# A change to a kernel

A Trainium2 kernel in raw Bass. Each change is traced through the code before it is run; then its result is given, and at the end why.

## The inputs

From the reference program:

~~~python
kernel_name = 'mk_decoder_preln_d1_seqx_r4_a1b0ee'
~~~

The reference program's inputs, by name, type and shape:

~~~text
x: float32 [4, 1024, 256]
ctx_1024: float32 [4, 64, 256]
L0_attn_W_in: float32 [256, 1024]
L0_attn_dw_kernel: float32 [4, 512]
L0_attn_pw_kernel: float32 [512, 512]
L0_attn_conv_bias: float32 [512]
L0_attn_W_x: float32 [512, 32]
L0_attn_W_dt: float32 [16, 512]
L0_attn_b_dt: float32 [512]
L0_attn_A_log: float32 [512, 8]
L0_attn_D: float32 [512]
L0_attn_W_out: float32 [512, 256]
L0_xattn_Wq: float32 [256, 1024]
L0_xattn_Wk: float32 [256, 1024]
L0_xattn_Wv: float32 [256, 1024]
L0_xattn_Wo: float32 [1024, 256]
L0_xattn_bo: float32 [256]
L0_ffn_wr: float32 [256, 8]
L0_ffn_br: float32 [8]
L0_ffn_w1: float32 [8, 256, 1024]
L0_ffn_b1: float32 [8, 1024]
L0_ffn_w2: float32 [8, 1024, 256]
L0_ffn_b2: float32 [8, 256]
~~~

## The kernel

This version passes the check below. Parts that the changes do not touch are left out, as marked.

~~~python
import concourse.bass as bass
from concourse import mybir
from contextlib import ExitStack
F32 = mybir.dt.float32
I32 = mybir.dt.int32
U32 = mybir.dt.uint32
BF16 = mybir.dt.bfloat16
ALU = mybir.AluOpType
ACT = mybir.ActivationFunctionType
AX = mybir.AxisListType
P = 128
B, S, D = 4, 1024, 256
DI, NS, KC, R = 512, 8, 4, 16
H, DH, M = 16, 64, 64
E, F = 8, 1024
EPS = 1e-5
T = 512
NC = B * S // T
TJ = T // P
KD = D // P
MB = DI // P
HC = H * DH // P
# ... lines 23 to 26 left out
RING = 4
# ... lines 28 to 37 left out
class Carver:
    def __init__(self, arena):
        self.arena, self.at = arena, 0
    def __call__(self, *shape):
# ... lines 42 to 44 left out
        part = self.arena[:, self.at:self.at + n]
        self.at += n
# ... lines 47 to 52 left out
def decoder_layer(nc, x, ctx_in, W_in, dwk, pwk, cbias, W_x, W_dt, b_dt, A_log, D_skip, W_out,
# ... lines 54 to 60 left out
    u_dram = dram("u_dram", (B, P, HC * D))
    bc_dram = dram("bc_dram", (2, 2 * NS, T))
# ... lines 63 to 96 left out
class Weights:
    LOADS = 11 + MB
    def __init__(self, sb, arrived, first_arrived):
# ... lines 100 to 105 left out
        self.taps = sb("taps", [P, MB, KC])
# ... lines 107 to 132 left out
def sequence_part(nc, sem, sb, arena, passed, ident, eps_col, scores_all, bank, pair_a, pair_b, x_t, weights,
# ... lines 134 to 138 left out
    u_sb = sb("u_att", [P, HC, D])
    part = Carver(arena)
    xa = part(TJ, D)
    xnT = part(2, KD, T)
    xp = part(MB, KC - 1 + T)
    cv = part(MB, T)
    delta = part(2, MB, T)
    u = part(MB, T)
    xc = part(MB, T)
    zg = part(MB, T)
    y_d = part(MB, T)
    y_g = part(MB, T)
    ring = part(RING, 2, T)
    dA = part(2, MB, T)
    hb = part(2, MB, T)
    xd = sb("xd", [R + 2 * NS, T])
    halo_cols = sb("halo_cols", [P, MB, KC - 1])
# ... lines 156 to 160 left out
    probsT = sb("probsT", [P, HC, P])
# ... lines 162 to 188 left out
    LN_DVE = 2 * TJ + 5
# ... lines 190 to 204 left out
    halo, conv = sem("halo"), sem("conv")
    xc_ready, zg_ready = sem("xc_ready"), sem("zg_ready")
    softplus_act, delta_ready, u_ready = sem("softplus_act"), sem("delta_ready"), sem("u_ready")
    bc_stored, ring_in = sem("bc_stored"), [sem(f"ring_in{s}") for s in range(RING)]
# ... lines 209 to 222 left out
    CONV = MB * KC + 1
# ... lines 224 to 230 left out
    def mm_dt(f):
        return mm_pw(f) + MB
    def mm_tr(g):
        return 0 if isinstance(g, int) and g == 0 else MM * g - MB
    def mm_x(g):
        return mm_tr(g) + KD
    TB = TJ + 1 + KD + 1
    def tb_less(a, before_last, last):
        return {NC - 2: before_last, NC - 1: last}.get(a, 0) if isinstance(a, int) else 0
    def tb_bc(f):
        return f if isinstance(f, int) and f < 2 else TB * (f - 2) + 2 + TJ
    def tb_ln2(a, j):
        return TB * a + 2 + j - tb_less(a, 0, 1)
    def tb_ln3(a, i):
        return TB * a + 3 + TJ + i - tb_less(a, 1, 2)
    def pa_out(c):
        return (1 + TJ) * c
    def pa_scores(a, j):
        return (1 + TJ) * a + 1 + j
    def schedule(eng, step):
        step(-2, -1, True, False, False, False, True)
        step(-1, -1, False, False, False, True, True)
        step(0, 0, True, True, False, True, True)
        with eng.Fori(0, B - 2) as b:
            step(2 * b + 1, b, False, True, True, True, True)
            step(2 * b + 2, b + 1, True, True, True, True, True)
        step(NC - 3, NC // 2 - 2, False, True, True, True, True)
        step(NC - 2, NC // 2 - 1, True, True, True, True, False)
        step(NC - 1, NC // 2 - 1, False, True, True, False, False)
        step(NC, NC // 2, True, False, True, False, False)
    def gu_use(pair, what=0):
        return KD + 5 * pair + what
    def at(c, iteration):
        return isinstance(c, int) and c == iteration
    def load_pair(eng, pair):
        s = pair % 2
        for w, src in enumerate((Wq, Wk, Wv)):
            eng.dma_start(pair_w[:, s, w].rearrange("p (k n) -> p k n", k=KD),
                          src[:, pair * P:(pair + 1) * P].rearrange("(k p) n -> p k n", p=P)
                          ).then_inc(pair_w_in[s], 16)
        eng.dma_start(pair_w[:, s, 3], Wo[pair * P:(pair + 1) * P, :]).then_inc(pair_w_in[s], 16)
    with nc.Block() as block:
        @block.sync
        def _(sp):
            def store_pair(pair):
                s = pair % 2
                sp.wait_ge(gu_free, gu_use(pair, 3) + 1)
                for k in range(KD):
                    sp.dma_start(g_dram.rearrange("b p (k n) -> p b k n", k=KD)[:, :, k, pair * P:(pair + 1) * P],
                                 g_out[:, s].rearrange("p (b k n) -> p b k n", b=B, k=KD)[:, :, k]
                                 ).then_inc(g_stored[s], 16)
                sp.wait_ge(gu_free, gu_use(pair, 4) + 1)
                sp.dma_start(u_dram.rearrange("b p (c d) -> p b c d", c=HC)[:, :, pair],
                             u_out[s].rearrange("p (b d) -> p b d", b=B)).then_inc(u_stored[s], 16)
                if pair + 2 < HC:
                    load_pair(sp, pair + 2)
            def load_ring(c, n, par):
                wait_apart(sp, ch_ready, NS * c + n - RING + 1, passed[0])
                src = bc_dram[par].rearrange("(g n) t -> g n t", n=NS)[:, n, :]
                sp.dma_start(ring[:, n % RING], src.partition_broadcast(P)).then_inc(ring_in[n % RING], 16)
            def step(c, half, starts, scan, att, conv_part, proj):
                a, f, g, par, other = c - 1, c + 1, c + 2, 0 if starts else 1, 1 if starts else 0
                if proj:
                    if not (isinstance(g, int) and g == 0):
                        wait_apart(sp, mm_full, mm_tr(f) + KD, passed[0])
                    sp.dma_start(xa, x_t[:, bass.ds(TJ * g, TJ), :]).then_inc(xa_in, 16)
                if scan:
                    wait_apart(sp, x2_stored[par], 16 * half + 16, passed[0])
                    wait_apart(sp, norm3.done, TJ * c + TJ, passed[0])
                    sp.dma_start(xr[:, par], x_t[:, bass.ds(TJ * c, TJ), :]).then_inc(xr_in[par], 16)
                    for n in range(RING, NS):
                        load_ring(c, n, par)
                        if at(c, 0):
                            for pair in ((2,), (), (3,), ())[n - RING]:
                                store_pair(pair)
                if at(c, -1):
                    store_pair(0)
                if conv_part:
                    wait_apart(sp, tb_free, tb_bc(f) + 2, passed[0])
                    sp.dma_start(bc_dram[other], xd[R:R + 2 * NS, :]).then_inc(bc_stored, 16)
                    wait_apart(sp, bc_stored, 16 * f + 16, passed[0])
                    for n in range(RING):
                        load_ring(f, n, other)
                if at(c, -1):
                    for pair in (1,):
                        store_pair(pair)
                if at(c, 0):
                    for pair in (4, 5, 6, 7):
                        store_pair(pair)
                if scan and starts:
                    if at(c, 0):
                        for s in range(2):
                            sp.wait_ge(g_stored[s], 16 * KD * (HC // 2))
                            sp.wait_ge(u_stored[s], 16 * (HC // 2))
                    wait_apart(sp, sc_full, TJ * c, passed[0])
                    sp.dma_start(g_sb[:], g_dram[bass.ds(half, 1)].rearrange(
                        "o p (k n) -> (o p) k n", k=KD)).then_inc(g_in, 16)
                    wait_apart(sp, ao_full, TJ * c, passed[0])
                    sp.dma_start(u_sb[:], u_dram[bass.ds(half, 1)].rearrange(
                        "o p (k n) -> (o p) k n", k=HC)).then_inc(u_in, 16)
                if att:
                    wait_apart(sp, ao_free, TJ * a + TJ + 1, passed[0])
                    sp.dma_start(x2_dram[:, bass.ds(TJ * a, TJ), :], xr[:, other]).then_inc(x2_stored[other], 16)
                    wait_apart(sp, norm3.done, TJ * a + 3 * TJ, passed[0])
                    sp.dma_start(xn3_dram[:, bass.ds(TJ * a, TJ), :], xn3).then_inc(xn3_stored, 16)
            sp.dma_start(ctx_sb, ctx_in.rearrange("b m d -> (b m) d").rearrange("(k p) d -> p k d", p=P)
                         ).then_inc(ctx_arrived, 16)
            schedule(sp, step)
            sp.wait_ge(x2_stored[0], 16 * (NC // 2 + 1))
            sp.wait_ge(x2_stored[1], 16 * (NC // 2 + 1))
            sp.wait_ge(xn3_stored, 16 * (NC + 1))
        @block.gpsimd
        def _(pool):
            pool.sem_inc(mm_free, 2)
            pool.sem_inc(tb_free, 1)
            pool.sem_inc(ao_free, 1)
            pool.sem_inc(sc_free, 1)
            pool.sem_inc(et_free, 1)
            pool.sem_inc(et_full, 2)
            pool.sem_inc(x2_stored[0], 16)
            pool.sem_inc(x2_stored[1], 16)
            pool.sem_inc(xn3_stored, 16)
            pool.sem_inc(norm3.done, 2 * TJ)
            nc.gpsimd.memset(ident[:], 0.0).then_inc(ident_zero, 1)
            pool.wait_ge(ident_zero, 1)
            nc.gpsimd.affine_select(out=ident[:], in_=ident[:], compare_op=ALU.not_equal, fill=1.0,
                                    base=0, pattern=[[-1, P]], channel_multiplier=1).then_inc(ident_ready, 1)
            def wait_left(c, n):
                if isinstance(c, int) and c < 0:
                    return
                if n == 0:
                    pool.wait_ge(ch_ready, NS * c + 1)
                elif n in GP_ADDS:
                    pool.wait_ge(yg_added, YG * c + GP_ADDS.index(n) + 1)
                else:
                    pool.wait_ge(yd_added, YD * c + dve_adds.index(n) + 1)
            def step(c, half, starts, scan, att, conv_part, proj):
                a, f, g, par, other = c - 1, c + 1, c + 2, 0 if starts else 1, 1 if starts else 0
                def dbu(c, n):
                    if n >= 2:
                        wait_left(c, n - 2)
                    else:
                        pool.wait_ge(u_ready, c + 1)
                        wait_left(c - 1, NS + n - 2)
                    pool.wait_ge(ring_in[n % RING], 16 * (2 * c + n // RING + 1))
                    nc.gpsimd.tensor_tensor(hb[:, n % 2], u, ring[:, n % RING, 0:1, :].broadcast_to([P, MB, T]),
                                            ALU.mult).then_inc(dbu_ready, 1)
                def add_up(n):
                    pool.wait_ge(ch_ready, NS * c + n + 1)
                    wait(pool, yg_added, YG * c + GP_ADDS.index(n))
                    nc.gpsimd.tensor_tensor(y_g, y_g, hb[:, n % 2], ALU.add).then_inc(yg_added, 1)
                def probabilities(j):
                    if not att:
                        return
                    pool.wait_ge(inv_ready, TJ * a + j + 1)
                    e3 = probs[:, j % 2].rearrange("p (h m) -> p h m", m=M)
                    nc.gpsimd.tensor_tensor(e3, e3, row_inv[:, j % 2, :, None].broadcast_to([P, H, M]),
                                            ALU.mult).then_inc(probs_ready, 1)
                if scan:
                    add_up(1)
                    dbu(c, 3)
                probabilities(0)
                if scan:
# ... lines 394 to 396 left out
                if scan:
# ... lines 398 to 401 left out
                if proj:
# ... lines 403 to 406 left out
                if scan:
                    dbu(c, 7)
                probabilities(2)
                if scan:
                    add_up(6)
                probabilities(3)
                if conv_part:
# ... lines 414 to 419 left out
                if at(c, -1):
                    pool.wait_ge(W.arrived, 16 * W.LOADS)
                if scan:
# ... lines 423 to 428 left out
        def _(act):
# ... lines 430 to 438 left out
            def make_gu(pair):
                s = pair % 2
                act.wait_ge(gu_full, gu_use(pair) + 1)
                nc.scalar.activation(wqT[:, s], pair_b[:, 0:D], ACT.Copy).then_inc(gu_free, 1)
                for w in range(2):
                    act.wait_ge(gu_full, gu_use(pair, 1 + w) + 1)
# ... lines 445 to 447 left out
                act.wait_ge(gu_full, gu_use(pair, 3) + 1)
                wait(act, g_stored[s], 16 * KD * (pair // 2))
                nc.scalar.activation(g_out[:, s], pair_a[:], ACT.Copy).then_inc(gu_free, 1)
                act.wait_ge(gu_full, gu_use(pair, 4) + 1)
                wait(act, u_stored[s], 16 * (pair // 2))
# ... lines 453 to 465 left out
            def step(c, half, starts, scan, att, conv_part, proj):
# ... lines 467 to 472 left out
                def decays(n):
                    if scan:
                        decay(c, n, par)
# ... lines 476 to 479 left out
                        nc.scalar.activation(zg[:, m], mm[m % 2][:], ACT.Copy).then_inc(mm_free, 1)
                def ln2_turned(a, j):
                    act.wait_ge(tb_full, tb_ln2(a, j) + 1)
                    nc.scalar.activation(xn2T[:, j % 2].rearrange("p k t -> p (k t)"), tb[:, 0:KD * P],
                                         ACT.Copy).then_inc(tb_free, 1)
                def exponentials(j):
                    if not att:
                        return
                    act.wait_ge(sc_free, pa_scores(a, j) + 2)
                    nc.scalar.activation(probs[:, j % 2], probs[:, j % 2], ACT.Exp, scale=SCALE).then_inc(exp_ready, 1)
                def probs_turned(j):
                    if not att:
                        return
                    act.wait_ge(et_full, TJ * a + j + 3)
                    wait(act, ao_full, TJ * a + j)
                    nc.scalar.activation(probsT[:].rearrange("p c t -> p (c t)"), pair_b[:],
                                         ACT.Copy).then_inc(et_free, 1)
                def ln1_turned():
                    for k in range(KD):
                        act.wait_ge(mm_full, mm_tr(g) + k + 1)
                        nc.scalar.activation(xnT[:, par, k], mm[k % 2][:], ACT.Copy).then_inc(mm_free, 1)
                def x_in_out(blocks):
                    if 0 in blocks:
                        wait(act, halo, g)
                    for m in blocks:
                        act.wait_ge(mm_full, mm_x(g) + m + 1)
                        nc.scalar.activation(xp[:, m, KC - 1:], mm[m % 2][:], ACT.Copy).then_inc(mm_free, 1)
                def pointwise_out(blocks):
                    if 0 in blocks:
                        wait(act, u_ready, f)
                        wait(act, yd_init, MB * f)
                    for m in blocks:
                        act.wait_ge(mm_full, mm_pw(f) + m + 1)
                        nc.scalar.activation(xc[:, m], mm[m % 2][:], ACT.Identity,
                                             bias=W.conv_bias[:, m:m + 1]).then_inc(mm_free, 1)
                def silu_z():
                    act.wait_ge(mm_free, mm_z(c) + MB + 2)
                    nc.scalar.activation(zg, zg, ACT.Silu).then_inc(zg_ready, 1)
                def silu_x():
                    act.wait_ge(mm_free, mm_pw(f) + MB + 2)
                    nc.scalar.activation(xc, xc, ACT.Silu).then_inc(xc_ready, 1)
                def low_rank_out():
                    wait(act, bc_stored, 16 * f)
                    act.wait_ge(tb_full, tb_bc(f) + 1)
                    nc.scalar.activation(xd[:], tb[0:R + 2 * NS, :], ACT.Copy).then_inc(tb_free, 1)
                def softplus_in():
                    wait(act, da_ready, MB * NS * c)
                    for m in range(MB):
                        act.wait_ge(mm_full, mm_dt(f) + m + 1)
                        src = mm[m % 2]
                        nc.scalar.activation(cv[:, m], src[:], ACT.Abs,
                                             bias=W.dt_bias[:, m:m + 1]).then_inc(softplus_act, 1)
                        nc.scalar.activation(delta[:, other, m], src[:], ACT.Relu,
                                             bias=W.dt_bias[:, m:m + 1]).then_inc(mm_free, 1)
                def softplus_out():
                    act.wait_ge(softplus_act, SOFTPLUS * f + MB)
                    nc.scalar.activation(cv, cv, ACT.Exp, scale=-1.0).then_inc(softplus_act, 1)
                    act.wait_ge(softplus_act, SOFTPLUS * f + MB + 1)
                    nc.scalar.activation(cv, cv, ACT.Ln, bias=1.0).then_inc(softplus_act, 1)
                if at(c, -2):
                    load_tables()
                if at(c, -1):
                    act.wait_ge(W.arrived, 16 * W.LOADS)
                    nc.scalar.activation(a_exp[:], W.a_log[:], ACT.Exp).then_inc(a_steps, 1)
                    act.wait_ge(a_steps, 1)
                    nc.scalar.mul(a_neg[:], a_exp[:], -1.0).then_inc(a_steps, 1)
                    act.wait_ge(a_steps, 2)
                    context_turned()
                    make_gu(0)
# ... lines 549 to 557 stand in the diff
                decays(3)
                if at(c, 0):
                    make_gu(3)
                probs_turned(0)
                if att:
                    ln2_turned(a, 2)
                decays(4)
                exponentials(1)
                if conv_part:
                    pointwise_out((0,))
                decays(5)
                if conv_part:
                    pointwise_out((1,))
                if proj:
                    rstd_start(norm1, g)
                if scan:
                    silu_z()
                probs_turned(1)
                if att:
                    ln2_turned(a, 3)
                if conv_part:
                    pointwise_out((2, 3))
                    silu_x()
                load_tables()
                decays(6)
                exponentials(2)
                if conv_part:
                    low_rank_out()
                decays(7)
                if conv_part:
                    softplus_in()
                if at(c, -1) or at(c, 0):
                    softplus_out()
                    for pair in ((1,) if at(c, -1) else (4, 5)):
                        make_gu(pair)
                if proj:
                    ln1_turned()
                exponentials(3)
                if conv_part and not (at(c, -1) or at(c, 0)):
                    softplus_out()
                if proj:
                    x_in_out((0, 1))
                probs_turned(2)
                probs_turned(3)
                if proj:
                    x_in_out((2, 3))
                if at(c, 0):
                    make_gu(6)
                    make_gu(7)
                if conv_part:
                    act.wait_ge(delta_ready, f + 1)
                    decay(f, 0, other)
                    decay(f, 1, other)
                if att:
                    rstd_start(norm3, a)
                    act.wait_ge(xn3_stored, 16 * a + 16)
                    normalise(norm3, a, xr[:, other], xn3)
                if conv_part:
                    wait(act, out_full, 2 * f)
                    for m in range(MB):
                        nc.scalar.activation(y_d[:, m], xc[:, m], ACT.Copy,
                                             scale=W.d_skip[:, m:m + 1]).then_inc(yd_init, 1)
                if att:
                    for k in range(KD):
                        act.wait_ge(tb_full, tb_ln3(a, k) + 1)
                        nc.scalar.activation(xn3T[:, k], tb[:], ACT.Copy).then_inc(tb_free, 1)
                if scan:
                    rstd_start(norm2, c)
                    if at(c, 0):
                        for s in range(2):
                            act.wait_ge(g_stored[s], 16 * KD * (HC // 2))
                            act.wait_ge(u_stored[s], 16 * (HC // 2))
                    normalise(norm2, c, xr[:, par], xn2)
                    ln2_turned(c, 0)
                if conv_part:
# ... lines 633 to 635 left out
        def _(dve):
# ... lines 637 to 644 left out
            def refine(n, base):
                at = LN_DVE * base + 2 * TJ
                dve.wait_ge(n.dve, at)
# ... lines 648 to 650 left out
                dve.wait_ge(n.dve, at + 1)
                nc.vector.tensor_tensor(n.tmp[:, 1], n.tmp[:, 0], n.r0[:], ALU.mult).then_inc(n.dve, 1)
                dve.wait_ge(n.dve, at + 2)
                nc.vector.tensor_scalar(n.tmp[:, 2], n.tmp[:, 1], -0.5, 1.5, ALU.mult, ALU.add).then_inc(n.dve, 1)
                dve.wait_ge(n.dve, at + 3)
                nc.vector.tensor_tensor(n.rstd[:], n.tmp[:, 2], n.r0[:], ALU.mult).then_inc(n.dve, 1)
                dve.wait_ge(n.dve, at + 4)
                nc.vector.scalar_tensor_tensor(out=n.shift[:], in0=n.mv[:, :, 0], scalar=-1.0, in1=n.rstd[:],
                                               op0=ALU.mult, op1=ALU.mult).then_inc(n.dve, 1)
            def step(c, half, starts, scan, att, conv_part, proj):
                a, f, g, par, other = c - 1, c + 1, c + 2, 0 if starts else 1, 1 if starts else 0
                def scan_state(c, n, starts):
                    if n == 0:
                        wait(dve, carry_ready, NS * c)
                    dve.wait_ge(dbu_ready, NS * c + n + 1)
                    for m in range(MB):
                        dve.wait_ge(da_ready, MB * (NS * c + n) + m + 1)
                        nc.vector.tensor_tensor_scan(
                            hb[:, n % 2, m], dA[:, n % 2, m], hb[:, n % 2, m],
                            0.0 if starts else carry[:, n, m:m + 1], ALU.mult, ALU.add).then_inc(h_ready, 1)
                    dve.wait_ge(h_ready, MB * (NS * c + n) + MB)
                    nc.vector.tensor_copy(carry[:, n], hb[:, n % 2, :, T - 1]).then_inc(carry_ready, 1)
                    dst = y_g if n == 0 else hb[:, n % 2]
                    dve.wait_ge(carry_ready, NS * c + n + 1)
                    nc.vector.tensor_tensor(dst, hb[:, n % 2], ring[:, n % RING, 1:2, :].broadcast_to([P, MB, T]),
                                            ALU.mult).then_inc(ch_ready, 1)
                    if n in dve_adds:
                        i = dve_adds.index(n)
                        if i == 0:
                            dve.wait_ge(yd_init, MB * (c + 1))
                        wait(dve, yd_added, YD * c + i)
                        dve.wait_ge(ch_ready, NS * c + n + 1)
                        nc.vector.tensor_tensor(y_d, y_d, hb[:, n % 2], ALU.add).then_inc(yd_added, 1)
                def less_max(j):
                    if not att:
                        return
                    dve.wait_ge(sc_full, TJ * a + j + 1)
                    s3 = pair_a[:].rearrange("p (h m) -> p h m", m=M)
                    nc.vector.tensor_reduce(row_max[:], s3, AX.X, ALU.max).then_inc(max_ready, 1)
                    dve.wait_ge(max_ready, TJ * a + j + 1)
                    dve.wait_ge(et_full, TJ * a + j + 1)
                    nc.vector.tensor_tensor(probs[:, j % 2].rearrange("p (h m) -> p h m", m=M), s3,
                                            row_max[:, :, None].broadcast_to([P, H, M]),
                                            ALU.subtract).then_inc(sc_free, 1)
                def row_sums(j):
                    if not att:
                        return
                    dve.wait_ge(exp_ready, TJ * a + j + 1)
                    nc.vector.tensor_reduce(row_sum[:], probs[:, j % 2].rearrange("p (h m) -> p h m", m=M),
                                            AX.X, ALU.add).then_inc(sum_ready, 1)
                    dve.wait_ge(sum_ready, TJ * a + j + 1)
                    nc.vector.reciprocal(row_inv[:, j % 2], row_sum[:]).then_inc(inv_ready, 1)
                def residual(j):
                    if not att:
                        return
                    if j == 0:
                        dve.wait_ge(bo_added, a + 1)
                    dve.wait_ge(ao_full, TJ * a + j + 1)
                    nc.vector.tensor_tensor(xr[:, other, j], ao[:, 0:D], xr[:, other, j], ALU.add).then_inc(ao_free, 1)
                def convolve(blocks, base):
                    for k in range(KC):
                        for i, m in enumerate(blocks):
                            src = xp[:, m, k:k + T]
                            if k == 0:
                                dve.wait_ge(mm_free, mm_x(f) + m + 3)
                                op = nc.vector.tensor_scalar(cv[:, m], src, W.taps[:, m, 0:1], None, ALU.mult)
                            else:
                                dve.wait_ge(conv, CONV * f + base + len(blocks) * (k - 1) + i + 1)
                                op = nc.vector.scalar_tensor_tensor(
                                    out=cv[:, m], in0=src, scalar=W.taps[:, m, k:k + 1], in1=cv[:, m],
                                    op0=ALU.mult, op1=ALU.add)
                            op.then_inc(conv, 1)
                def state(n):
                    if scan:
# ... lines 725 to 731 stand in the diff
                        nc.vector.tensor_copy(xp[:, :, 0:KC - 1], halo_cols[:]).then_inc(conv, 1)
                    else:
                        nc.vector.memset(xp[:, :, 0:KC - 1], 0.0).then_inc(conv, 1)
# ... lines 735 to 745 stand in the diff
                residual(0)
                if proj:
                    dve.wait_ge(xa_in, 16 * g + 16)
                    wait(dve, norm1.done, TJ * g)
                    statistics(norm1, g, xa)
                state(4)
                less_max(2)
                if proj:
                    refine(norm1, g)
                state(5)
                row_sums(2)
                less_max(3)
                state(6)
                residual(1)
                row_sums(3)
                state(7)
                if conv_part:
                    dve.wait_ge(softplus_act, SOFTPLUS * (f + 1))
                    dve.wait_ge(mm_free, mm_dt(f) + MB + 2)
                    nc.vector.tensor_tensor(delta[:, other], delta[:, other], cv, ALU.add).then_inc(delta_ready, 1)
                residual(2)
                if scan:
                    dve.wait_ge(yg_added, YG * (c + 1))
                    dve.wait_ge(yd_added, YD * (c + 1))
                    nc.vector.tensor_tensor(y_d, y_d, y_g, ALU.add).then_inc(y_sum, 1)
                    dve.wait_ge(y_sum, c + 1)
                    dve.wait_ge(zg_ready, c + 1)
                    nc.vector.tensor_tensor(y_d, y_d, zg, ALU.mult).then_inc(y_ready, 1)
                residual(3)
                if att:
                    dve.wait_ge(ao_free, TJ * a + TJ + 1)
                    statistics(norm3, a, xr[:, other])
                    refine(norm3, a)
                if conv_part:
                    scan_state(f, 0, not starts)
                if scan:
                    dve.wait_ge(xr_in[par], 16 * half + 16)
                    for i in range(2):
                        two = xr[:, par, 2 * i:2 * i + 2]
                        dve.wait_ge(out_full, 2 * c + i + 1)
                        op = nc.vector.tensor_tensor(two, pair_a[:, 512 * i:512 * (i + 1)].rearrange(
                            "p (j d) -> p j d", d=D), two, ALU.add)
                        op.then_inc(sc_free if i else x1_added, 1)
                    dve.wait_ge(x1_added, c + 1)
                    dve.wait_ge(sc_free, pa_out(c) + 2)
                    statistics(norm2, c, xr[:, par])
                    refine(norm2, c)
                if att:
                    dve.wait_ge(tb_full, tb_ln3(a, KD) + 1)
                    nc.vector.tensor_tensor(scores_all[:, bass.ds(TJ * a, TJ), :],
                                            tb[:, 0:TJ * E].rearrange("p (j e) -> p j e", e=E),
                                            W.br[:, None, :].broadcast_to([P, TJ, E]),
                                            ALU.add).then_inc(tb_free, 1)
                if conv_part:
                    scan_state(f, 1, not starts)
            schedule(dve, step)
        @block.tensor
        def _(pe):
            pe.wait_ge(ident_ready, 1)
            pe.wait_ge(W.first_arrived, 16)
            def turn_context():
                pe.wait_ge(ctx_arrived, 16)
                for k in range(KD):
                    for t in range(BM // P):
                        last = nc.tensor.transpose(pair_a[:, k * 512 + t * P:k * 512 + (t + 1) * P],
                                                   ctx_sb[:, t, k * P:(k + 1) * P], ident[:])
                    last.then_inc(gu_full, 1)
            def make_gu(pair):
                s = pair % 2
                wq, wk, wv = (pair_w[:, s, w].rearrange("p (k n) -> p k n", k=KD) for w in range(3))
                pe.wait_ge(pair_w_in[s], 64 * (pair // 2 + 1))
                pe.wait_ge(gu_free, gu_use(pair))
# ... lines 818 to 825 left out
                pe.wait_ge(gu_free, gu_use(pair, 2))
# ... lines 827 to 831 left out
                pe.wait_ge(gu_free, gu_use(pair, 3))
# ... lines 833 to 836 left out
            def step(c, half, starts, scan, att, conv_part, proj):
# ... lines 838 to 856 left out
                def x_in(blocks):
                    if 0 in blocks:
                        pe.wait_ge(mm_free, mm_tr(g) + KD + 2)
                    for m in blocks:
                        dst = mm_take(mm_x(g), m)
                        for k in range(KD):
                            last = nc.tensor.matmul(dst[:], W.w_in[:, k, m * P:(m + 1) * P], xnT[:, par, k],
                                                    start=(k == 0), stop=(k == KD - 1))
                        last.then_inc(mm_full, 1)
                def z_in(blocks):
                    for m in blocks:
                        dst = mm_take(mm_z(f), m)
                        for k in range(KD):
                            last = nc.tensor.matmul(dst[:], W.w_in[:, k, DI + m * P:DI + (m + 1) * P],
                                                    xnT[:, other, k], start=(k == 0), stop=(k == KD - 1))
                        last.then_inc(mm_full, 1)
                def turn_probs(j):
# ... lines 874 to 877 left out
                    for hc in range(HC):
                        last = nc.tensor.transpose(pair_b[:, hc * P:(hc + 1) * P],
                                                   probs[:, j % 2, hc * P:(hc + 1) * P], ident[:])
                    last.then_inc(et_full, 1)
                def attend(j):
                    if not att:
                        return
                    pe.wait_ge(et_free, TJ * a + j + 2)
                    pe.wait_ge(ao_free, TJ * a + j + 1)
                    for hc in range(HC):
                        last = nc.tensor.matmul(ao[:, 0:D], probsT[:, hc], u_sb[:, hc],
                                                start=(hc == 0), stop=(hc == HC - 1))
                    last.then_inc(ao_full, 1)
                if att:
                    ln2_turn(a, 1)
                    scores(a, 1)
                    if not starts:
                        pe.wait_ge(u_in, 16 * half + 16)
                turn_probs(0)
                if att:
                    ln2_turn(a, 2)
                attend(0)
                if conv_part:
                    if at(c, -1):
                        pe.wait_ge(W.arrived, 16 * W.LOADS)
                        turn_context()
                        make_gu(0)
                    if at(c, 0):
                        make_gu(2)
                        make_gu(3)
                    pe.wait_ge(conv, CONV * (f + 1))
                for m in range(MB):
                    if att and m == 2:
                        scores(a, 2)
                        turn_probs(1)
                        ln2_turn(a, 3)
                    if conv_part:
                        dst = mm_take(mm_pw(f), m)
                        for k in range(MB):
                            last = nc.tensor.matmul(dst[:], W.pw[:, k, m * P:(m + 1) * P], cv[:, k],
                                                    start=(k == 0), stop=(k == MB - 1))
                        last.then_inc(mm_full, 1)
                attend(1)
                if conv_part:
                    pe.wait_ge(xc_ready, f + 1)
                    pe.wait_ge(tb_free, tb_bc(f) + 1)
                    for k in range(MB):
                        last = nc.tensor.matmul(tb[0:R + 2 * NS, :], W.w_x[:, k], xc[:, k],
                                                start=(k == 0), stop=(k == MB - 1))
                    last.then_inc(tb_full, 1)
                if att:
                    scores(a, 3)
                if conv_part:
                    pe.wait_ge(tb_free, tb_bc(f) + 2)
                    for m in range(MB):
                        nc.tensor.matmul(mm_take(mm_dt(f), m)[:], W.w_dt[:, m * P:(m + 1) * P], xd[0:R, :],
                                         start=True, stop=True).then_inc(mm_full, 1)
                if at(c, -1) or at(c, 0):
                    for pair in ((1,) if at(c, -1) else (4, 5)):
                        make_gu(pair)
                if proj:
                    pe.wait_ge(norm1.done, TJ * g + TJ)
                    for k in range(KD):
                        dst = mm_take(mm_tr(g), k)
                        for j in range(TJ):
                            last = nc.tensor.transpose(dst[:, j * P:(j + 1) * P], xa[:, j, k * P:(k + 1) * P],
                                                       ident[:])
                        last.then_inc(mm_full, 1)
                    x_in((0, 1))
# ... lines 947 to 959 stand in the diff
                    for j in range(TJ):
                        for k in range(MB):
                            last = nc.tensor.matmul(pair_a[:, j * D:(j + 1) * D], y_d[:, k, j * P:(j + 1) * P],
                                                    W.w_out[:, k], start=(k == 0), stop=(k == MB - 1))
# ... lines 964 to 970 stand in the diff
                        pe.wait_ge(tb_free, tb_ln3(a, k) + 1)
                        for j in range(TJ):
                            last = nc.tensor.transpose(tb[:, j * P:(j + 1) * P], xn3[:, j, k * P:(k + 1) * P],
                                                       ident[:])
                        last.then_inc(tb_full, 1)
                    pe.wait_ge(tb_free, tb_ln3(a, KD) + 1)
                    for j in range(TJ):
                        for k in range(KD):
                            last = nc.tensor.matmul(tb[:, j * E:(j + 1) * E], xn3T[:, k, j * P:(j + 1) * P],
                                                    W.wr[:, k], start=(k == 0), stop=(k == KD - 1))
# ... lines 981 to 986 stand in the diff
                if conv_part:
                    z_in((2, 3))
            schedule(pe, step)
def expert_part(nc, sem, sb_in, passed, ident, scores_all, bank, pair_a, pair_b, w1_sb, w2_sb, w1_in, w2_in,
                b1, b2, x2_dram, xn3_dram, out_rows):
    x2_rows = x2_dram.rearrange("p t d -> (p t) d")
    xn3_rows = xn3_dram.rearrange("p t d -> (p t) d")
    with ExitStack() as st:
        def sb(name, shape, dt=F32):
            return sb_in(st, name, shape, dt)
        tile_expert = sb("tile_expert", [P, NT], I32)
        get_row = sb("get_row", [P, NT], U32)
        put_row = sb("put_row", [P, NT], U32)
        b1_sb = sb("b1_sb", [P, E, KF])
        b2_sb = sb("b2_sb", [P, E, D])
        bias_in = sem("bias_in")
        consts, const_steps, route = sem("route_consts"), sem("const_steps"), sem("route_steps")
        counts_ready, cols_ready, rows_ready = sem("counts_ready"), sem("cols_ready"), sem("rows_ready")
        with ExitStack() as rt:
            def rb(name, shape, dt=F32):
                return sb_in(rt, name, shape, dt)
            e_less = rb("e_less", [P, TT, E])
            tri = rb("tri", [P, P])
            ones = rb("ones", [P, P])
            k128 = rb("k128", [P, E, TT])
            tile_no = rb("tile_no", [P, NT, E])
            edges = rb("edges", [P, NT + 1])
            col_no = rb("col_no", [P, P])
            part_no = rb("part_no", [P, 1])
            tt_no = rb("tt_no", [P, TT])
            best = rb("best", [P, TT])
            is_best = rb("is_best", [P, TT, E])
            pick = rb("pick", [P, TT, E])
            first = rb("first", [P, TT])
            onehot = rb("onehot", [P, TT, E])
            within = rb("within", [P, TT, E])
            total = rb("total", [P, E, TT])
            upto = rb("upto", [P, E, TT])
            more = rb("more", [P, E, TT])
            tiles = rb("tiles", [P, E])
            tiles_end = rb("tiles_end", [P, E])
            base = rb("base", [P, E])
            offs = rb("offs", [P, TT, E])
            slot = rb("slot", [P, TT])
            past = rb("past", [P, NT, E])
            expert_f = rb("expert_f", [P, NT])
            expert_c = rb("expert_c", [P, NT])
            reached = rb("reached", [P, TT, NT + 1])
            tiles_to = rb("tiles_to", [P, TT])
            start = rb("start", [P, TT])
            place = rb("place", [P, TT])
            at_place = rb("at_place", [P, TT, P], BF16)
            at_tile = rb("at_tile", [P, TT, 3, NT], BF16)
            found = rb("found", [P, 3, NT])
            get_f = rb("get_f", [P, NT])
            put_f = rb("put_f", [P, NT])
            skip_f = rb("skip_f", [P, NT])
            STEPS_TILE = 19 + E
            with nc.Block() as block:
                @block.sync
                def _(sp):
                    sp.dma_start(b1_sb[:], b1.rearrange("e (k p) -> p e k", p=P),
                                 allow_slow_non_contiguous=True).then_inc(bias_in, 16)
                    sp.dma_start(b2_sb[:], b2.partition_broadcast(P)).then_inc(bias_in, 16)
                    sp.wait_ge(bias_in, 32)
                @block.gpsimd
                def _(pool):
                    kw = dict(allow_small_or_imprecise_dtypes=True)
# ... lines 1055 to 1321 left out
~~~

## The check

Each version is built for the chip and then run in the instruction-level simulator with its race detector on. The run must end, and the outputs must be finite and agree with the reference within bounds. A version can fail by a data race, a semaphore race, a deadlock, NaN or inf, wrong values, a read of memory that it has not written, or a refusal by the build. The simulator fills memory that was never written with NaN and refuses most reads of bytes that still belong to an earlier tile.

## Change 1, to the kernel above

~~~diff
--- before.py
+++ after.py
@@ -549,9 +549,9 @@
                 if att and not scan:
                     act.wait_ge(out_full, 2 * NC)
                     load_experts(act)
+                decays(2)
                 if att:
                     ln2_turned(a, 1)
-                decays(2)
                 if at(c, 0):
                     make_gu(2)
                 exponentials(0)
@@ -725,7 +725,6 @@
                         scan_state(c, n, starts)
                 if at(c, -1):
                     dve.wait_ge(W.arrived, 16 * W.LOADS)
-                less_max(0)
                 if conv_part:
                     wait(dve, halo, f)
                     if starts:
@@ -735,11 +734,12 @@
                     dve.wait_ge(conv, CONV * f + 1)
                     wait(dve, delta_ready, f)
                     convolve((0, 1), 1)
+                less_max(0)
+                if conv_part:
+                    convolve((2, 3), 1 + 2 * KC)
+                    nc.vector.tensor_copy(halo_cols[:], xp[:, :, T:T + KC - 1]).then_inc(halo, 1)
                 row_sums(0)
                 state(2)
-                if conv_part:
-                    convolve((2, 3), 1 + 2 * KC)
-                    nc.vector.tensor_copy(halo_cols[:], xp[:, :, T:T + KC - 1]).then_inc(halo, 1)
                 less_max(1)
                 state(3)
                 row_sums(1)
@@ -947,13 +947,13 @@
                 turn_probs(2)
                 attend(2)
                 turn_probs(3)
-                if proj:
-                    x_in((2, 3))
                 if at(c, 0):
                     make_gu(6)
                     make_gu(7)
                     pe.wait_ge(gu_free, gu_use(HC))
                 attend(3)
+                if proj:
+                    x_in((2, 3))
                 if scan:
                     pe.wait_ge(y_ready, c + 1)
                     pe.wait_ge(sc_free, pa_out(c) + 1)
@@ -964,7 +964,7 @@
                         if j % 2:
                             last.then_inc(out_full, 1)
                 if conv_part:
-                    z_in((0, 1))
+                    z_in((0,))
                 if att:
                     pe.wait_ge(norm3.done, TJ * a + 3 * TJ)
                     for k in range(KD):
@@ -981,6 +981,9 @@
                     last.then_inc(tb_full, 1)
                 if scan:
                     ln2_turn(c, 0)
+                if conv_part:
+                    z_in((1,))
+                if scan:
                     if starts:
                         pe.wait_ge(g_in, 16 * half + 16)
                     scores(c, 0)
~~~

### Trace

1. The hunks in order.
 - ACT: `decays(2)` moves ahead of `ln2_turned(a, 1)`. It touches dA slot 0, da_ready, tb and tb_free.
 - DVE: `less_max(0)` leaves its place ahead of the halo work.
 - DVE: `less_max(0)` lands after `convolve((0, 1), 1)`. `convolve((2, 3), 1 + 2 * KC)` and the halo copy move ahead of `row_sums(0)` and `state(2)`. This touches conv, halo, cv, xp, pair_a, probs and sc_free.
 - PE: `x_in((2, 3))` moves behind `make_gu(6)`, `make_gu(7)`, the `gu_free` wait and `attend(3)`. It touches mm banks 0 and 1, mm_full and gu_full.
 - PE: `z_in((0, 1))` shrinks to `z_in((0,))`.
 - PE: `z_in((1,))` is added between `ln2_turn(c, 0)` and `scores(c, 0)`.

2. Hunk 1. Does `decays(2)` need something that `ln2_turned(a, 1)` releases? Slot 0 of dA was last read by the n=0 scan, and DVE issues that as `scan_state(f, 0, ...)` at the end of the previous step. The body of `decay` is left out. ACT's own increments to da_ready and to tb_free each keep their order. At c = -2, -1 and 0, att is False, so nothing is reordered there. No printed line gives a fault.

3. Hunks 2 and 3. Do the conv counts still match? One halo write gives 17f+1. Base 1 yields 8 more and base 9 yields 8 more, so the total is 17 = `CONV`. The two convolve calls keep their order. The halo copy still follows `convolve((2, 3))`, and PE's wait `CONV * (f + 1)` is unchanged. `less_max` needs sc_full from scores that PE issues in the previous step (j=0), so moving it later only delays `sc_free`. The convolve waits `mm_free >= mm_x(f) + m + 3`, which the previous step's `x_in_out` meets. This closes for the counts.

4. Hunk 4, first trips. In step -2 (g=0) only proj is set. `at(c, 0)` is False and att is False, so PE issues tr 2 and x 4, and mm_full = 6. In step -1 (f=0, g=1) PE issues pw 4, dt 4, tr 2, x 4 and z 4, and mm_full = 24. `make_gu(6)` is absent in both, so nothing stands between the two `x_in` calls on PE that waits.

5. Hunk 4, step 0: `step(0, 0, True, True, False, True, True)`, so proj is True, att is False and g = 2. Here pw and dt bring mm_full to 32, which agrees with `mm_tr(2)` = 32 if MM = 18, the count per step found above. Two turns and `x_in((0, 1))` bring it to 36. Then `mm_x(2)` = 34.
 ACT's order, unchanged, is `x_in_out((0, 1))`, the two `probs_turned` calls (which return at once), `x_in_out((2, 3))`, then `make_gu(6)`, `make_gu(7)`.
 For m=2 ACT executes `act.wait_ge(mm_full, mm_x(g) + m + 1)`, which is mm_full >= 37.
 PE's new order is `make_gu(6)`, `make_gu(7)`, `pe.wait_ge(gu_free, gu_use(HC))`, `attend(3)`, then `x_in((2, 3))`.

6. Can PE pass its gu waits without ACT? Per pair, ACT's `make_gu` has the wqT copy, a `w in range(2)` loop, the g_out copy and a u part. That makes the five uses of `gu_use`, whose base is KD = 2. After pairs 0 to 5 the count is 2 + 30 = 32. PE's `make_gu(6)` passes `gu_use(6)` = 32, then meets `pe.wait_ge(gu_free, gu_use(pair, 2))` = 34. At the latest it meets `gu_use(8)` = 42. The printed wqT and g_out increments for pairs 6 and 7 sit on ACT behind its mm_full wait, so 42 cannot be reached.
 Lines of the ACT `make_gu` are left out, but the printed wqT and g_out copies suffice. No printed line outside PE increments mm_full; Pool's opening `sem_inc` calls name mm_free and not mm_full.

7. Could PE run `x_in((2, 3))` ahead of the wait? The Trainium skill's TensorE page allows only weight loads to be pulled forward, and matmuls stay in program order; the sem wait precedes them in PE's stream in any case. ACT's queue is strict FIFO, so `make_gu(6)` cannot overtake its copy. The cycle is closed: ACT waits for PE's third x block, and PE waits for ACT's gu_free.

8. Hunks 5 and 6. z blocks stay in the order 0, 1, 2, 3 on PE, so mm_full counts keep their meaning. ACT's z copies are partly left out. In step -1 neither att nor scan holds, so the order is as before.

9. Steps -2 and -1 issue in effect the same order on PE and ACT as before, and the DVE reordering there involves no live `less_max` or `state`. The first fault met is therefore the circular wait in step 0, certain on every schedule. The forecast is that the run stops in a deadlock, with ACT on mm_full >= 37 and PE on gu_free inside `make_gu(6)`.

Verdict before the run: it deadlocks (chance of passing: 2 in 100).

### Result

The version deadlocked.

~~~text
DeadlockException: Deadlock detected!
simulate(): machine quiescent with 53 timeline(s) still parked — deadlock:
  core 0 I-1302: parked on SemWait { wait: SyncWait { sync_type: semaphore, id: 133, ant_name: Some("mm_full"), wait_mode: sem_ge_imm, wait_value: Some(37), wait_reg: None }, receive_overhead_ns: 8 }
  core 0 I-158: parked on SemWait { wait: SyncWait { sync_type: semaphore, id: 125, ant_name: Some("gu_free"), wait_mode: sem_ge_imm, wait_value: Some(36), wait_reg: None }, receive_overhead_ns: 0 }
  core 0 I-2709: parked on SemWait { wait: SyncWait { sync_type: semaphore, id: 158, ant_name: Some("da_ready"), wait_mode: sem_ge_imm, wait_value: Some(33), wait_reg: None }, receive_overhead_ns: 7 }
[cut]
~~~

## Trying a fix

Steps 5 to 7 found this: mm_full 37 is ACT's wait for x block 2. The printed gu_free 36 is SP's, gu_use(6, 3) + 1 in store_pair(6), and da_ready 33 is DVE's; PE's line is cut. ACT must copy x blocks 2 and 3 after make_gu(7), matching PE's order.

~~~diff
--- before.py
+++ after.py
@@ -600,9 +600,9 @@
                 probs_turned(2)
                 probs_turned(3)
-                if proj:
-                    x_in_out((2, 3))
                 if at(c, 0):
                     make_gu(6)
                     make_gu(7)
+                if proj:
+                    x_in_out((2, 3))
                 if conv_part:
                     act.wait_ge(delta_ready, f + 1)
~~~

In step 0 ACT now serves pairs 6 and 7 first, so PE reaches gu_free 42 and issues x_in((2, 3)). All counts stay. In later steps attend(3) needs residual(2), whose printed ACT inputs precede the x copies. SP's stores of pairs 4 and 5 need no x block 2 or 3. The main risk is a left-out wait in the z copies or in decay, which a moved z block or decays(2) could meet. Chance of passing: 89 in 100.

The patched version passed the check.

The run confirms that giving ACT the order of PE cures the deadlock; the patched version was not run on a chip. The whole change stays. In step 0 ACT's copies of x blocks 2 and 3 now come behind its copies for pairs 6 and 7. "ACT must copy" is too strong: `x_in((2, 3))` could return ahead of `make_gu(6)` on PE. That "gu_free 36 is SP's" is likely, as some gu lines are left out. No hunk was tested alone.

## Why change 1 failed

The deciding rule comes from the code: two engines must not each await work that the other issues later. Before the change PE and ACT both took x blocks 2 and 3 ahead of pairs 6 and 7, and that shared order protected these lines. The Trainium skill adds strict FIFO on ACT and matmuls in program order, so a chip would hang too (not run).

The trace in hindsight. The forecast was right, by the right cause; steps 5 to 7 decided it.

Step 4 is false in "In step -2 (g=0) only proj is set": `step(-2, -1, True, False, False, False, True)` also sets `starts`. Its counts of 6 and 24 stand.

Step 9's "PE on gu_free inside `make_gu(6)`" follows from the printed wait of step 6, but the printed part of the message shows no such park. Step 6 leaned on ACT's partly unprinted `make_gu`, yet the printed wqT and g_out copies suffice. Step 2 left the body of `decay` open and step 8 ACT's z copies. The patched version keeps those reorderings, so the check accepts them together with the new order on ACT.

To carry over. When a block that increments one semaphore is moved past waits on another semaphore in an engine's stream, compare the issue order of the same two groups on the engine that consumes the one and raises the other, here ACT. Do this in every step where both groups are live, here step 0.
